# A change to a kernel

A Trainium2 kernel in raw Bass. Each change is traced through the code before it is run; then its result is given, and at the end why.

## The inputs

From the reference program:

~~~python
kernel_name = 'mk_gnn_ffn_d4_gnn_r32_2f7deb'
~~~

The reference program's inputs, by name, type and shape:

~~~text
x: float32 [625, 256]
src: int32 [10000]
dst: int32 [10000]
edge_type_2: int32 [10000]
L0_gnn_W_l: float32 [256, 256]
L0_gnn_W_r: float32 [256, 256]
L0_gnn_b_r: float32 [256]
L0_ffn_ln1_w: float32 [256]
L0_ffn_ln2_w: float32 [256]
L0_ffn_wq: float32 [256, 256]
L0_ffn_wk: float32 [128, 256]
L0_ffn_wv: float32 [128, 256]
L0_ffn_wo: float32 [256, 256]
L0_ffn_router_w: float32 [8, 256]
L0_ffn_w1: float32 [8, 682, 256]
L0_ffn_w2: float32 [8, 256, 682]
L0_ffn_w3: float32 [8, 682, 256]
L1_gnn_W_rel: float32 [2, 256, 256]
L1_gnn_b_rel: float32 [2, 256]
L1_gnn_W_ih: float32 [1024, 256]
L1_gnn_b_ih: float32 [1024]
L1_gnn_b_hh: float32 [1024]
L1_gnn_W1: float32 [128, 256]
L1_gnn_b1: float32 [128]
L1_gnn_W2: float32 [128, 128]
L1_gnn_b2: float32 [128]
L1_gnn_W3: float32 [256, 128]
L1_gnn_b3: float32 [256]
L1_ffn_gamma: float32 [256]
L1_ffn_beta: float32 [256]
L1_ffn_Wr: float32 [256, 8]
L1_ffn_br: float32 [8]
L1_ffn_W1: float32 [8, 256, 512]
L1_ffn_b1: float32 [8, 512]
L1_ffn_W2: float32 [8, 512, 256]
L1_ffn_b2: float32 [8, 256]
L2_gnn_W_u: float32 [8, 256]
L2_gnn_b_u: float32 [8]
L2_gnn_W_v: float32 [8, 256]
L2_ffn_router_w: float32 [8, 256]
L2_ffn_w1: float32 [8, 256, 256]
L2_ffn_b1: float32 [8, 256]
L2_ffn_w2: float32 [8, 256, 256]
L2_ffn_b2: float32 [8, 256]
L3_gnn_dWl1: float32 [3, 256, 256]
L3_gnn_dWr1: float32 [3, 256, 256]
L3_gnn_db1: float32 [3, 256]
L3_gnn_dWl2: float32 [3, 256, 256]
L3_gnn_dWr2: float32 [3, 256, 256]
L3_gnn_db2: float32 [3, 256]
L3_gnn_pool_w: float32 [3, 256]
L3_gnn_uWl1: float32 [2, 256, 256]
L3_gnn_uWr1: float32 [2, 256, 256]
L3_gnn_ub1: float32 [2, 256]
L3_gnn_uWl2: float32 [2, 256, 256]
L3_gnn_uWr2: float32 [2, 256, 256]
L3_gnn_ub2: float32 [2, 256]
L3_ffn_W1: float32 [256, 1024]
L3_ffn_b1: float32 [1024]
L3_ffn_Wg: float32 [1024, 8]
L3_ffn_bg: float32 [8]
L3_ffn_Wd: float32 [8, 1024, 256]
L3_ffn_bd: float32 [8, 256]
~~~

## The kernel

This version passes the check below. Parts that the changes do not touch are left out, as marked.

~~~python
from contextlib import ExitStack
import numpy as np
import concourse.bass as bass
from concourse import mybir
F32 = mybir.dt.float32
BF16 = mybir.dt.bfloat16
F16 = mybir.dt.float16
I32 = mybir.dt.int32
ALU = mybir.AluOpType
ACT = mybir.ActivationFunctionType
AX = mybir.AxisListType
N = 625
D = 256
E = 10000
TP = 125
NT = N // TP
# ... lines 17 to 30 left out
SLOTS = 128
# ... lines 32 to 42 left out
NTH = {L: j for j, L in enumerate(PICKS)}
def rounds(L, i):
    b = i % AHEAD[L]
    earlier = sum(len(range(b, BLOCKS[M], AHEAD[M])) for M in PICKS if M < L and b < AHEAD[M])
# ... lines 47 to 49 left out
    earlier = sum(len(range(b, BLOCKS[M], BUFFERS[M])) for M in BUFFERS if M < L and b < BUFFERS[M])
# ... lines 51 to 55 left out
class Fields:
    def __init__(self, *fields):
        self.at, self.size = {}, 0
        for name, width in fields:
            self.at[name] = (self.size, width)
            self.size += width
    def __call__(self, tensor, name, parts=128):
        a, w = self.at[name]
        return tensor[0:parts, a:a + w]
CONST = Fields(("ident", 128), ("ones", 128), ("iota", 626), ("cos", NT * 64), ("sin", NT * 64),
               ("causal", TP), ("before", TP), ("before8", 64), ("groups", 2 * NG), ("cummean", 3 * 313))
# ... lines 67 to 69 left out
COLS = Fields(("ln1_w", KD), ("ln2_w", KD), ("b_rel", 2 * KD), ("b_ih", 6), ("b_hh", 6), ("g_b1", 1), ("g_b2", 1),
# ... lines 71 to 77 left out
def build(nc, io, out):
    with ExitStack() as ctx:
# ... lines 80 to 83 left out
        const = sb("const", [128, CONST.size])
# ... lines 85 to 92 left out
        X = sb("X", [TP, NT, D])
        XN = sb("XN", [TP, NT, D])
        XWE = sb("XWE", [TP, NT, D + 1])
        ROOT = sb("ROOT", [TP, NT, D])
        XT = sb("XT", [128, KD, N])
        ST = sb("ST", [128, KD, N])
        AT = sb("AT", [TP, NT, N])
        MB = sb("MB", [128, NT * N])
        arena = sb("arena", [128, max(2 * NT * N, WG.size)])
        ring = sb("ring", [128, 2, SLOT0])
        HT = sb("HT", [128, 8 * N])
        col = sb("col", [TP, 256])
# ... lines 105 to 113 left out
        scratch = sb("scratch", [TP, 2 * NT * NX * NX])
# ... lines 115 to 119 left out
        PS = ctx.enter_context(nc.psum_tensor("PS", [128, 8, 512], F32))
        PF = PS[:, :, :].rearrange("p b n -> p (b n)")
        ident = CONST(const, "ident")
        ones = CONST(const, "ones")
# ... lines 124 to 131 left out
        chain = sem("chain")
# ... lines 133 to 141 left out
        scores_full, nmax_ready, probs_ready = sem("scores_full"), sem("nmax_ready"), sem("probs_ready")
        pt_full, pt_copied, y_out_full, y_taken = (sem(x) for x in ("pt_full", "pt_copied", "y_out_full", "y_taken"))
# ... lines 144 to 167 left out
        def view(tensor, at, parts, *shape):
            size = int(np.prod(shape))
            v = tensor[0:parts, at:at + size]
            if len(shape) == 2:
                v = v.rearrange("p (a b) -> p a b", a=shape[0])
            if len(shape) == 3:
                v = v.rearrange("p (a b c) -> p a b c", a=shape[0], b=shape[1])
            return v
        gate64 = view(scratch, 0, TP, 2, NT, NX * NX)
        nodes = view(MB, 0, TP, 3 * ET).bitcast(I32).rearrange("p (a e) -> p a e", a=3)
        nodef = view(MB, 3 * ET, TP, 3, ET)
        iota16 = view(MB, 6 * ET, TP, 313).bitcast(F16)
        src_hot = HT[0:TP, 0:GE * 313].bitcast(BF16).rearrange("p (q n) -> p q n", q=GE)
        dst_hot = HT[0:TP, GE * 313:GE * (313 + TP)].bitcast(BF16).rearrange("p (q n) -> p q n", q=GE)
        inside = view(HT, 2000, TP, NT, ET)
        local = view(HT, 2400, TP, NT, ET)
# ... lines 184 to 194 stand in the diff
        XH = view(HT, 0, TP, NT, NX * 33)
        ex = view(HT, NT * NX * 33, TP, 2, N)
        raw = [view(ring[:, b, :], 1100, TP, NT, N) for b in range(2)]
        turned_h = [view(arena, b * NT * N, TP, NT, N) for b in range(2)]
        sums_t = ROOT[0:33, :, :].rearrange("p t n -> p (t n)")[:, 0:N]
        zz = ST
        vcol = gate[:, 0]
        maskb = view(MB, 0, TP, NT, N)
        wn = col[:, 244:247]
        no_edge = col[:, 240:241]
        XL = {1: view(MB, 0, TP, 3, D), 2: view(MB, 768, TP, 2, D), 3: view(MB, 1280, TP, 1, D)}
        XLT = {1: view(MB, 1536, 128, KD, 313), 2: view(MB, 2162, 128, KD, 157)}
        SKIP = {0: view(ring[:, 0, :], 8 * D, TP, NT, D), 1: view(ring[:, 1, :], 8 * D, TP, 3, D)}
        PT = view(HT, 0, TP, NT, 313)
        BM = view(HT, NT * 313, TP, NT, 313)
        ADJ = {1: view(HT, 2 * NT * 313, TP, 3, 313), 2: view(HT, (2 * NT + 3) * 313, TP, 2, 157)}
# ... lines 211 to 213 left out
        ST2 = view(MB, 0, 128, KD, N)
        scoreb = scratch[:, 0:N]
        v02 = gate[:, 1]
        xt_of = {1: XT, 2: XT}
# ... lines 218 to 231 left out
        chosen = view(MB, 0, TP, 24).bitcast(BF16).rearrange("p (t e) -> p t e", e=NX)
        order = view(MB, 24, TP, NT + 1, NX)
        passed = view(MB, 72, TP, NT + 1, NX, 4)
        full = view(MB, 264, TP, NT + 1, NX)
        ahead8 = view(MB, 312, TP, NX, NX)
        ahead = view(MB, 376, TP, NX)
        skipped = view(MB, 384, TP, NX)
        place = view(MB, 392, TP, NT, NX)
        blk = view(MB, 432, TP, NT, NX)
        blk0 = view(MB, 472, TP, NT, NX)
        where_rows = view(MB, 752, TP, 4 * NT)
        in_block_rows = view(MB, 772, TP, 2 * NT * MOST)
        values_rows = view(MB, 942, TP, 2 * NT * MOST).bitcast(BF16)
        in_slot_rows = view(MB, 1112, TP, 2 * NT * SLOTS // 2).bitcast(BF16)
        ended_rows = view(MB, 1752, 1, (MOST - NX) * NX)
        share = view(MB, 1824, TP, NT)
# ... lines 248 to 250 left out
        xs_rows = {0: view(spare, 2 * NT * D, 128, 4, D), 1: view(spare, 2 * NT * D, 128, 4, D),
                   3: view(HT, 0, 128, 4, HID3)}
        xs = {0: [view(HT, 3 * M0 * SLOTS + b * D, 128, KD, SLOTS) for b in range(2)],
              1: [view(HT, 2 * M1 * SLOTS + b * D, 128, KD, SLOTS) for b in range(2)],
              3: [view(w0, b * HID3, 128, M3, SLOTS) for b in range(2)]}
        ST_flat = ST[:, :, :].rearrange("p k n -> p (k n)")
# ... lines 257 to 263 left out
        hidden_rows = ([view(w1, b * HID3, TP, HID3) for b in range(3)]
                       + [view(XWE[:, :, :].rearrange("p t n -> p (t n)"), 0, TP, HID3), view(MB, 1840, TP, HID3)])
        acted1 = [view(HT, b * M1 * SLOTS, 128, M1, SLOTS) for b in range(2)]
        gated = [view(HT, b * M0 * 128, 128, M0, SLOTS) for b in range(2)]
        swish = view(HT, 2 * M0 * 128, 128, M0, SLOTS)
# ... lines 269 to 271 left out
        def hot(L):
            return MB[0:TP, 512:512 + NT * PICKS[L] * NX].rearrange("p (t k e) -> p t k e", t=NT, k=PICKS[L])
        def picked(L):
            return MB[0:TP, 592:592 + 2 * NT * PICKS[L] * NX].rearrange("p (c t k e) -> p c t k e", c=2, t=NT, k=PICKS[L])
# ... lines 276 to 291 left out
        def _(pe):
# ... lines 293 to 303 left out
            def emptied():
                pe.wait_ge(act_free, n["a"])
                pe.wait_ge(dve_free, n["v"])
            def transposes(src, rows_=N, wait=True):
                ts = tiles(rows_)
                for part in (ts[:4], ts[4:]):
                    if not part:
                        continue
                    banks = dve_bank(), act_bank()
                    for t, c0, c in part:
                        if wait:
                            n["xn"] += 1
                            pe.wait_ge(xn_ready, n["xn"])
                        mm = [pe.transpose(PS[:, banks[k], c0 - part[0][1]:c0 - part[0][1] + c],
                                           src[0:c, t, k * 128:(k + 1) * 128], ident[0:c, 0:c]) for k in range(KD)]
                    mm[0].then_inc(dve_full, 1)
                    mm[1].then_inc(act_full, 1)
# ... lines 321 to 325 left out
            def sage_sums(adj, rows_, adj_tiles=False):
                ts = tiles(rows_)
                emptied()
                for t, c0, c in ts:
# ... lines 330 to 332 left out
                    for s, s0, sc in ts:
                        mm = pe.matmul(PS[0:c, bank, 0:D + 1], adj[0:sc, s, c0:c0 + c], XWE[0:sc, s, :],
# ... lines 335 to 349 left out
            def logits_turned(src_t, w, kk):
# ... lines 351 to 358 left out
                for t, c0, c in tiles(N):
                    mm = pe.transpose(PS[0:TP, bank, t * NX:(t + 1) * NX], combT[:, c0:c0 + c], ident[0:NX, 0:NX])
                mm.then_inc(dve_full, 1)
            def bias2(which):
                pe.wait_ge(comb_ready, which)
                for part in (range(4), range(4, 5)):
                    bank = act_bank()
                    for t in part:
                        mm = pe.transpose(PS[0:NX, bank, (t - part[0]) * TP:(t - part[0] + 1) * TP],
                                          comb[:, t, :], ident[0:TP, 0:TP])
# ... lines 369 to 385 left out
            def edges():
# ... lines 387 to 395 left out
                emptied()
                for t, c0, c in tiles(N):
                    root_tile(dve_bank(), XT, wv(w0, W0, "wl", KD), c0, c).then_inc(dve_full, 1)
                emptied()
                pe.wait_ge(ranges_ready, 1)
                for d in range(NT):
# ... lines 402 to 424 left out
                    for k in range(KD):
                        pe.matmul(PS[0:TP, 5 + d % 3, 0:D], XT[:, k, d * TP:(d + 1) * TP],
# ... lines 427 to 437 left out
            def layer0_attention():
                transposes(ROOT)
                emptied()
                wqkv = wv(w0, W0, "wqkv", KD)
                for t, c0, c in tiles(N):
                    bank = dve_bank()
                    for k in range(KD):
                        mm = pe.matmul(PS[0:c, bank, :], XT[:, k, c0:c0 + c], wqkv[:, k, :],
                                       start=(k == 0), stop=(k == KD - 1))
                    mm.then_inc(dve_full, 1)
                for t, c0, c in tiles(N):
                    pe.wait_ge(rope_ready, t + 1)
                    bank = dve_bank()
                    for k in range(3):
                        mm = pe.transpose(PS[:, bank, k * TP:(k + 1) * TP], qk[:, t, k * 128:(k + 1) * 128],
# ... lines 453 to 512 stand in the diff
                    mm.then_inc(dve_full, 1)
            def places(L):
                bank = dve_bank()
                pe.wait_ge(pattern_ready, 3)
                pe.wait_ge(chosen_ready, NTH[L] + 1)
                pe.matmul(PS[0:TP, bank, 0:(NT + 1) * NX], upper, chosen.rearrange("p t e -> p (t e)"),
                          start=True, stop=False)
                for t in range(NT):
                    later = NT - t
# ... lines 522 to 534 left out
            def turn_rows(L, i):
# ... lines 536 to 539 left out
                for k in range(KD):
                    mm = pe.transpose(PS[:, 7, k * 128:(k + 1) * 128], xs_rows[L][:, i % depth, k * 128:(k + 1) * 128],
                                      ident)
                mm.then_inc(xs_full[L], 1)
            def layer0_moe():
                transposes(ROOT)
                emptied()
                logits(XT, wv(w0, W0, "router", KD), KD)
                places(0)
                slot_table(0)
                emptied()
                def up(i):
# ... lines 552 to 558 left out
                    for bank, ms in enumerate(((0, 1), (2, 3), (4,))):
                        w = len(ms) * SLOTS
                        for j in range(2):
                            for m in ms:
                                at = j * w + (m - ms[0]) * SLOTS
                                for k in range(KD):
                                    mm = pe.matmul(PS[:, bank, at:at + SLOTS], both[:, j, k, m * 128:(m + 1) * 128],
# ... lines 566 to 590 left out
            def moe(L, blocks, floats1):
                hid = HT[:, 0:blocks * N].rearrange("p (m n) -> p m n", m=blocks)
                per = 2 * blocks
                with pe.Fori(0, NX // 2) as i:
                    for b in range(2):
# ... lines 596 to 598 left out
                        for half, (c0, c) in enumerate(HALVES):
# ... lines 600 to 618 left out
            def layer1_gnn():
                transposes(XN)
                emptied()
                w_rel = W1(w1, "w_rel").rearrange("p (r k n) -> p r k n", r=2, k=KD)
                for r in range(2):
                    feature_major(w_rel[:, r], KD, KD, XT)
                    pe.wait_ge(act_free, n["a"])
                    for t, c0, c in tiles(N):
                        bank = dve_bank()
                        root_tile(bank, ST, w_rel[:, r], c0, c).then_inc(dve_full, 1)
# ... lines 629 to 640 left out
                feature_major(wv(w1, W1, "w_ih", KD), KD, 6, ST)
                pe.wait_ge(cell_ready, 2)
                feature_major(wv(w1, W1, "w1", KD), KD, 1, XT)
                pe.wait_ge(act_free, n["a"])
                feature_major(wv(w1, W1, "w2", 1), 1, 1, ST[:, 0:1, :])
                pe.wait_ge(act_free, n["a"])
                for t, c0, c in tiles(N):
                    bank = dve_bank()
                    pe.matmul(PS[0:c, bank, 0:D], ST[:, 1, c0:c0 + c], W1(w1, "w3"), start=True,
                              stop=True).then_inc(dve_full, 1)
                emptied()
# ... lines 652 to 691 left out
            def layer2_gnn():
# ... lines 693 to 709 left out
                steps = NX * NT
# ... lines 711 to 718 left out
                def turn(n_):
                    q, pt = n_ % 2, 4 + 2 * (n_ % 2)
                    pe.wait_ge(gat_exp, n_ + 1)
                    if n_ >= 2:
                        pe.wait_ge(gat_pt, n_ - 1)
                    for s in range(NT):
                        at = pt * 512 + s * 128
                        mm = pe.transpose(PF[0:TP, at:at + TP], ex[:, q, s * TP:(s + 1) * TP], ident[0:TP, 0:TP])
                    mm.then_inc(gat_tr, 1)
                def output(h, sources):
                    if sources[0] == 0:
                        pe.wait_ge(gat_pt, (h + 1) * NT)
                        if h == NX - 1:
                            pe.wait_ge(raw_done, NX * NT)
                        elif h:
                            pe.wait_ge(gat_taken, h)
                    for s in sources:
                        for half, (c0, c) in enumerate(HALVES):
                            mm = pe.matmul(PS[0:33, sums_bank(h) + half, 0:c], XH[:, s, h * 33:(h + 1) * 33],
                                           turned_h[h % 2][:, s, c0:c0 + c], start=(s == 0), stop=(s == NT - 1))
                    if sources[-1] == NT - 1:
                        mm.then_inc(gat_full, 1)
# ... lines 741 to 925 left out
        def _(dve):
            n = {"v": 0, "chain": 0, "norm": 0}
            def link(ins):
                n["chain"] += 1
                ins.then_inc(chain, 1)
                dve.wait_ge(chain, n["chain"])
            def taken(ins):
                ins.then_inc(dve_free, 1)
# ... lines 934 to 943 left out
            def turned(pt):
                return PF[0:TP, pt * 512:pt * 512 + NT * 128].rearrange("p (k n) -> p k n", k=NT)[:, :, 0:TP]
# ... lines 946 to 988 left out
            def take_transposes(dst, rows_=N, scale=None, bias=None):
                ts = tiles(rows_)
                for part in (ts[:4], ts[4:]):
                    if not part:
                        continue
                    c0, c1 = part[0][1], part[-1][1] + part[-1][2]
                    b = bank()
                    if scale is None:
                        taken(dve.tensor_copy(dst[:, 0, c0:c1], PS[:, b, 0:c1 - c0]))
                    elif bias is None:
                        taken(dve.tensor_scalar(dst[:, 0, c0:c1], PS[:, b, 0:c1 - c0], scale[:, 0:1], None, ALU.mult))
                    else:
                        taken(dve.tensor_scalar(dst[:, 0, c0:c1], PS[:, b, 0:c1 - c0], scale[:, 0:1], bias[:, 0:1],
                                                ALU.mult, ALU.add))
# ... lines 1003 to 1012 left out
            def sage(rows_, level, first, finish):
                ts = tiles(rows_)
                rd = 80 + 8 * level
                for t, c0, c in ts:
# ... lines 1017 to 1020 left out
                    ins = dve.scalar_tensor_tensor(ROOT[0:c, t, :], PS[0:c, b, 0:D], col[0:c, rd + t:rd + t + 1],
# ... lines 1022 to 1077 left out
            def mix_rows(L):
                chained()
                for t in range(NT):
                    dve.wait_ge(mixed_in[t], 32 * (NTH[L] + 1))
                    for k in range(PICKS[L]):
                        ins = dve.scalar_tensor_tensor(X[:, t, :], mixed[L][:, t, k, :], mixes(L)[:, t, k:k + 1],
# ... lines 1084 to 1092 left out
            def routing(L):
# ... lines 1094 to 1149 left out
                link(dve.tensor_reduce(ahead, ahead8, AX.X, ALU.add))
                link(dve.scalar_tensor_tensor(skipped, ahead, NX - 1.0, e8, ALU.add, ALU.subtract))
                dve.tensor_tensor(blk0, full[:, 0:NT, :], every(e8), ALU.add)
                link(dve.scalar_tensor_tensor(blk, full[:, 0:NT, :], 1.0, every(skipped), ALU.min, ALU.mult))
                link(dve.tensor_tensor(blk, blk, blk0, ALU.add))
                for c, v in enumerate((place, blk)):
                    ins = dve.tensor_tensor(picked_[:, c], hot_, v.unsqueeze(2).broadcast_to([TP, NT, K, NX]), ALU.mult)
                link(ins)
                link(dve.tensor_reduce(where_, picked_.rearrange("p c t k e -> p c (t k) e"), AX.X, ALU.add))
# ... lines 1159 to 1168 left out
                e1 = CONST(const, "iota", 1)
# ... lines 1170 to 1173 left out
                link(dve.tensor_reduce(spill[:, 0:more], ended(L), AX.X, ALU.add))
                dve.tensor_scalar(spill_i[:, 0:more], spill[:, 0:more], NX - 1.0, None, ALU.min).then_inc(spill_ready, 1)
                b = bank()
                taken(dve.tensor_copy(table[:, 0:2 * blocks], PS[:, b, 0:2 * blocks]))
# ... lines 1178 to 1208 left out
            def edges():
# ... lines 1210 to 1214 left out
                dve.tensor_copy(iota16, CONST(const, "iota", TP))
                dve.memset(XWE[:, :, D:D + 1], 1.0)
# ... lines 1217 to 1222 left out
                for d in range(NT):
                    ins = dve.tensor_scalar(scratch[:, d * ET:(d + 1) * ET], local[:, d, :], 0.0, None, ALU.is_ge)
                link(ins)
                for d in range(NT):
                    dve.scalar_tensor_tensor(inside[:, d, :], local[:, d, :], float(TP),
                                             scratch[:, d * ET:(d + 1) * ET], ALU.is_lt,
                                             ALU.mult).then_inc(inside_ready, 1)
                dve.wait_ge(inside_ready, NT)
                for d in range(NT):
                    ins = dve.scalar_tensor_tensor(local[:, d, :], nodef[:, 2, :], float(TP), local[:, d, :],
                                                   ALU.mult, ALU.add)
                link(ins)
                for d in range(NT):
                    ins = dve.scalar_tensor_tensor(local[:, d, :], local[:, d, :], 1.0, inside[:, d, :],
# ... lines 1237 to 1245 left out
                dve.tensor_reduce(found, PS[0:1, 7, 0:NT * ET].rearrange("p (d g q) -> p d g q", d=NT, q=GE), AX.X,
                                  ALU.add).then_inc(dve_free, 4)
                dve.wait_ge(dve_free, 4)
                take_transposes(XT)
                link(dve.tensor_scalar(found, found, 0.0, None, ALU.is_gt))
                weights = CONST(const, "groups", 1).rearrange("p (a g) -> p a g", a=2)
                for j, v in enumerate((first, last)):
                    link(dve.tensor_tensor(v, found, weights[:, j:j + 1, :].broadcast_to([1, NT, NG]), ALU.mult))
                    link(dve.tensor_reduce(lim[:, j, :], v, AX.X, ALU.max))
# ... lines 1255 to 1281 left out
                dve.wait_ge(adj_copied, NT)
                dve.wait_ge(adj_copied_act, NT)
                for d in range(NT):
                    cut = slice(d * TP, (d + 1) * TP)
                    dve.tensor_tensor(AT[:, :, cut], A0T[:, :, cut], A1T[:, :, cut], ALU.add).then_inc(at_ready, 1)
            def layer0_gnn():
                dve.wait_ge(at_ready, NT)
                dve.wait_ge(root_ready, NT)
                sage(N, 0, True, add_to_x)
# ... lines 1291 to 1296 stand in the diff
                cos = CONST(const, "cos", TP).rearrange("p (t n) -> p t n", t=NT)
                sin = CONST(const, "sin", TP).rearrange("p (t n) -> p t n", t=NT)
                for t in range(NT):
                    b = bank()
                    src = PS[0:TP, b, 0:384].rearrange("p (h n) -> p h n", h=6)
                    r0 = rope[:, 0, :].rearrange("p (h n) -> p h n", h=6)
                    r1 = rope[:, 1, :].rearrange("p (h n) -> p h n", h=6)
                    def per_head(v, n0, n1):
                        return v[:, t, n0:n1].unsqueeze(1).broadcast_to([TP, 6, n1 - n0])
# ... lines 1306 to 1356 stand in the diff
                own_banks()
            def layer0_moe():
                rms_norm()
                dve.tensor_tensor(X[:, :, :], X[:, :, :], XN[:, :, :], ALU.add).then_inc(chain, 1)
                n["chain"] += 1
                take_transposes(XT, scale=COLS(cols, "ln2_w"))
                dve.memset(chosen[:, NT, :], 0.0)
                for b in range(2):
                    dve.memset(gated[b][:, M0 - 1, :], 0.0)
# ... lines 1366 to 1368 left out
                for i in range(BLOCKS[0]):
                    if i >= 2:
                        dve.wait_ge(ys_full[0], i - 1)
                    for bank, ms in enumerate(((0, 1), (2, 3), (4,))):
                        dve.wait_ge(silu_ready, 3 * i + bank + 1)
                        w, m = len(ms) * SLOTS, ms[0]
                        ins = dve.tensor_tensor(gated[i % 2][:, m:m + len(ms), :], swish[:, m:m + len(ms), :],
                                                PS[:, bank, w:2 * w].rearrange("p (m n) -> p m n", n=SLOTS), ALU.mult)
                        if bank == 2:
                            ins = dve.tensor_tensor(gated[i % 2][SPLIT:TAIL0, M0 - 1, :], swish[SPLIT:TAIL0, M0 - 1, :],
# ... lines 1379 to 1386 left out
            def layer1_gnn():
# ... lines 1388 to 1390 left out
                take_transposes(XT)
                for r in range(2):
                    for t in range(NT):
                        b = bank()
                        taken(dve.tensor_tensor(msg[r][:, t, 0:D], PS[0:TP, b, 0:D],
# ... lines 1396 to 1402 left out
                for k in range(KD):
                    dve.wait_ge(cell_tanh, k + 1)
                    dve.tensor_tensor(XT[:, k, :], lstm[:, 4 + k, :], ST2[:, k, :], ALU.mult).then_inc(cell_ready, 1)
                dve.wait_ge(x_biased, 1)
                add_and_measure()
            def layer1_moe():
# ... lines 1409 to 1411 left out
                take_transposes(XT, scale=COLS(cols, "gamma"), bias=COLS(cols, "beta"))
# ... lines 1413 to 1428 left out
                for t in range(NT):
                    b = bank()
                    taken(dve.tensor_tensor(X[:, t, :], X[:, t, :], PS[0:TP, b, 0:D], ALU.add))
                own_banks()
                mix_rows(1)
            def layer2_gnn():
                layer_norm(X, XN, True, measured=True)
                take_transposes(XT)
# ... lines 1437 to 1443 left out
                taken(dve.tensor_copy(vcol, PS[0:TP, b, 0:NT * NX].rearrange("p (t e) -> p t e", t=NT)))
# ... lines 1445 to 1452 left out
                out_h = scratch[:, 0:NT * 32]
                def masked(h, t):
                    if t == 0:
                        dve.wait_ge(u_full, h + 1)
                    dve.tensor_tensor_reduce(raw[h % 2][:, t, :], PF[0:TP, 0:N], maskb[:, t, :],
                                             1.0, -3.0e38, ALU.subtract, ALU.max,
# ... lines 1459 to 1470 left out
                def count_edges(s):
                    h, t, pt = s // NT, s % NT, 4 + 2 * (s % 2)
# ... lines 1473 to 1475 left out
                    dve.tensor_tensor(turned_h[h % 2][:, :, t * TP:(t + 1) * TP], turned(pt),
                                      AT[:, :, t * TP:(t + 1) * TP], ALU.mult).then_inc(gat_pt, 1)
                def normalise(h):
# ... lines 1479 to 1482 left out
                    link(dve.reciprocal(rden, den))
# ... lines 1484 to 1535 left out
            def layer3_gnn():
                layer_norm(X, XN, True, measured=True)
                score = col[:, 168:168 + NT]
                rank = col[:, 176:176 + NT]
                tie = [col[:, 184 + 8 * j:184 + 8 * j + NT] for j in range(2)]
                for i in range(3):
# ... lines 1542 to 1549 left out
                    def dot(t, c):
                        dve.tensor_tensor_reduce(scratch[0:c, (t % 2) * D:(t % 2 + 1) * D], ROOT[0:c, t, :], pw[0:c, :],
                                                 1.0, 0.0, ALU.mult, ALU.add, score[0:c, t:t + 1]).then_inc(chain, 1)
# ... lines 1553 to 1556 left out
                    link(dve.tensor_scalar(score, score, wn[:, i:i + 1], None, ALU.mult))
                    tanh_scores(score, i)
                    for t, c0, c in ts:
                        ins = dve.tensor_scalar(diag[:, t, :], ident[0:TP, 0:TP], score[:, t:t + 1], None, ALU.mult)
                    ins.then_inc(diag_ready, 1)
                    for t, c0, c in ts:
                        ins = dve.tensor_scalar(ROOT[0:c, t, :], ROOT[0:c, t, :], score[0:c, t:t + 1], None, ALU.mult)
                    link(ins)
                    for part in (ts[:4], ts[4:]):
                        if part:
                            c0, c1 = part[0][1], part[-1][1] + part[-1][2]
                            b = bank()
                            taken(dve.tensor_copy(scoreb[:, c0:c1], PS[0:TP, b, 0:c1 - c0]))
                    own_banks()
                    link(dve.memset(tie[0], 0.0))
                    for t, c0, c in ts:
                        dve.tensor_scalar(ST[0:c, 0, c0:rows_], scoreb[0:c, c0:rows_], score[0:c, t:t + 1], 0.0,
                                          ALU.is_gt, ALU.add, accum_out=rank[0:c, t:t + 1])
                        if c0:
                            dve.tensor_scalar(ST[0:c, 0, 0:c0], scoreb[0:c, 0:c0], score[0:c, t:t + 1], 0.0,
                                              ALU.is_ge, ALU.add, accum_out=tie[0][0:c, t:t + 1])
                        link(dve.scalar_tensor_tensor(ST[0:c, 1, 0:c], scoreb[0:c, c0:c0 + c], score[0:c, t:t + 1],
                                                      CONST(const, "before", TP)[0:c, 0:c], ALU.is_equal, ALU.mult,
                                                      accum_out=tie[1][0:c, t:t + 1]))
                    for t, c0, c in ts:
                        ins = dve.tensor_tensor(rank[0:c, t:t + 1], rank[0:c, t:t + 1], tie[0][0:c, t:t + 1], ALU.add)
                    link(ins)
                    for t, c0, c in ts:
                        ins = dve.tensor_tensor(rank[0:c, t:t + 1], rank[0:c, t:t + 1], tie[1][0:c, t:t + 1], ALU.add)
                    link(ins)
                    for t, c0, c in ts:
                        ins = dve.tensor_scalar(PT[0:c, t, 0:kept], CONST(const, "iota", TP)[0:c, 0:kept],
                                                rank[0:c, t:t + 1], None, ALU.is_equal)
                    ins.then_inc(perm_ready, 1)
                    for kt, k0, kc in ks:
                        b = bank()
                        taken(dve.tensor_copy(XL[i + 1][0:kc, kt, :], PS[0:kc, b, 0:D]))
# ... lines 1594 to 1598 left out
                for i in (1, 0):
                    ts = tiles(LEVELS[i])
                    for t, c0, c in ts:
                        skip = SKIP[i][0:c, t, :]
                        if c0 < LEVELS[3 if i else 1]:
                            b = bank()
                            taken(dve.tensor_tensor(skip, PS[0:c, b, 0:D], skip, ALU.add))
                            own_banks()
                        dve.tensor_scalar(ROOT[0:c, t, :], skip, 0.0, None, ALU.max).then_inc(xn_ready, 1)
                    take_transposes(ST, LEVELS[i])
                    if i:
                        for t, c0, c in ts:
                            b = bank()
                            taken(dve.tensor_tensor(XN[0:c, t, :], PS[0:c, b, 0:D],
# ... lines 1613 to 1617 left out
            def layer3_moe():
                dve.memset(chosen[:, NT, :], 0.0)
                layer_norm(X, XN, True, measured=True)
                take_transposes(XT)
# ... lines 1622 to 1635 left out
                for t in range(NT):
                    b = bank()
                    taken(dve.tensor_tensor(X[:, t, :], X[:, t, :], PS[0:TP, b, 0:D], ALU.add))
# ... lines 1639 to 1654 left out
        def _(act):
# ... lines 1656 to 1660 left out
            def take_transposes(dst, rows_=N, scale=None, bias=None):
                ts = tiles(rows_)
                for part in (ts[:4], ts[4:]):
                    if not part:
                        continue
                    c0, c1 = part[0][1], part[-1][1] + part[-1][2]
                    b = bank()
                    act.activation(dst[:, 1, c0:c1], PS[:, b, 0:c1 - c0], ACT.Identity,
                                   scale=1.0 if scale is None else scale[:, 1:2],
                                   bias=0.0 if bias is None else bias[:, 1:2]).then_inc(act_free, 1)
            def take_projected(rows_):
                for t, c0, c in tiles(rows_):
                    b = bank()
                    act.activation(XWE[0:c, t, 0:D], PS[0:c, b, 0:D], ACT.Copy).then_inc(act_free, 1)
            def feature_major(m_blocks, func, dst, bias):
                for m in range(m_blocks):
                    for c0, c in HALVES:
                        b = bank()
                        act.activation(dst(m)[:, c0:c0 + c], PS[:, b, 0:c], func, bias=bias(m)).then_inc(act_free, 1)
            def take_logits(name):
                for c0, c in HALVES:
                    b = bank()
                    act.activation(combT[:, c0:c0 + c], PS[0:NX, b, 0:c], ACT.Identity,
                                   bias=COLS(cols, name, NX)).then_inc(act_free, 1)
            def gating(L):
                act.wait_ge(logit_ready, L + 1)
                act.activation(gate[:, 1], gate[:, 1], ACT.Exp).then_inc(exp_ready, 1)
            def edges():
                take_transposes(XT)
                for d in range(NT):
                    act.wait_ge(adj_full, d + 1)
                    for r in range(2):
                        ins = act.activation(AR[r][:, 0:3, d * TP:(d + 1) * TP], PS[0:TP, 0:3, r * TP:(r + 1) * TP],
                                             ACT.Copy)
                    ins.then_inc(adj_copied_act, 1)
                    act.wait_ge(root_full, d + 1)
# ... lines 1697 to 1714 stand in the diff
                for i in range(BLOCKS[0] + 1):
                    if i < BLOCKS[0]:
                        for bank, ms in enumerate(((0, 1), (2, 3), (4,))):
                            act.wait_ge(pair_full, 3 * i + bank + 1)
                            w, m = len(ms) * SLOTS, ms[0]
                            if i:
                                act.wait_ge(pair_taken, 3 * (i - 1) + bank + 1)
                            ins = act.activation(swish[:, m:m + len(ms), :],
                                                 PS[:, bank, 0:w].rearrange("p (m n) -> p m n", n=SLOTS), ACT.Silu)
                            if bank == 2:
# ... lines 1725 to 1734 left out
            def layer1_gnn():
                take_transposes(XT)
                act.wait_ge(bsum_ready, 1)
                for r in range(2):
                    feature_major(KD, ACT.Relu, lambda m: ST[:, m, :],
                                  lambda m: COLS(cols, "b_rel")[:, r * KD + m:r * KD + m + 1])
                feature_major(KD, ACT.Identity, lambda m: ST[:, m, :], lambda m: 0.0)
                for m in range(6):
                    for c0, c in HALVES:
                        b = bank()
                        act.activation(lstm[:, m, c0:c0 + c], PS[:, b, 0:c], ACT.Tanh if m in (2, 3) else ACT.Sigmoid,
                                       bias=bsum[:, m:m + 1]).then_inc(act_free, 1)
# ... lines 1747 to 1751 left out
                feature_major(1, ACT.Relu, lambda m: ST[:, 0, :], lambda m: COLS(cols, "g_b1"))
                feature_major(1, ACT.Relu, lambda m: ST[:, 1, :], lambda m: COLS(cols, "g_b2"))
            def hidden(L, blocks, at):
                hid = HT[:, 0:blocks * N].rearrange("p (m n) -> p m n", m=blocks)
                act.sem_inc(hid_free[L], 4)
                with act.Fori(0, NX // 2) as i:
                    for b in range(2):
                        for half, (c0, c) in enumerate(HALVES):
                            for m in range(blocks):
                                ch = (b * 2 + half) * blocks + m
                                act.wait_ge(hid_full[L], i * (4 * blocks) + (ch + 1))
                                act.activation(hid[:, m, c0:c0 + c], PS[:, ch % 4, 0:c], ACT.Gelu,
                                               bias=ring[:, b, at + m:at + m + 1]).then_inc(hid_free[L], 1)
# ... lines 1765 to 1768 left out
            def layer1_moe():
                take_transposes(XT, scale=COLS(cols, "gamma"), bias=COLS(cols, "beta"))
                take_logits("l1_br")
                gating(1)
                for i in range(BLOCKS[1]):
                    if i >= 2:
                        act.wait_ge(ys_full[1], i - 1)
                    for m in range(M1):
                        act.wait_ge(act1_full, 2 * i + m // 2 + 1)
                        act.activation(acted1[i % 2][:, m, :],
                                       PS[:, 2 * (i % 2) + m // 2, m % 2 * SLOTS:(m % 2 + 1) * SLOTS], ACT.Gelu,
                                       bias=expert1[i % 7][:, SIZE1 - M1 + m:SIZE1 - M1 + m + 1]).then_inc(act1_taken, 1)
                turn_comb()
            def layer2_gnn():
                for d in range(NT):
                    for c0, c in ((0, 500), (500, 125)):
                        b = bank()
                        act.activation(maskb[:, d, c0:c0 + c], PS[0:TP, b, 0:c], ACT.Relu, scale=NEG,
                                       bias=no_edge).then_inc(act_free, 1)
                take_transposes(XT)
                for c0, c in HALVES:
                    b = bank()
                    act.activation(uT[:, c0:c0 + c], PS[0:NX, b, 0:c], ACT.Identity,
                                   bias=COLS(cols, "b_u", NX)).then_inc(act_free, 1)
                act.wait_ge(v_ready, 1)
                def scaled(s):
# ... lines 1795 to 1798 left out
                    act.activation(zz[0:TP, s % 2, :], raw[h % 2][:, t, :], ACT.Identity, scale=0.2,
                                   bias=v02[:, t, h:h + 1]).then_inc(z02_done, 1)
                def take_sums(h):
# ... lines 1802 to 1804 left out
                    for half, (c0, c) in enumerate(HALVES):
# ... lines 1806 to 1808 left out
                for s in range(NX * NT):
# ... lines 1810 to 1817 left out
                    act.activation(ex[:, s % 2, :], zz[0:TP, s % 2, :], ACT.Exp,
                                   bias=col[:, 200 + 8 * (h % 2) + t:201 + 8 * (h % 2) + t]).then_inc(gat_exp, 1)
                for h in (NX - 2, NX - 1):
                    take_sums(h)
            def layer2_moe():
                take_transposes(XT)
# ... lines 1824 to 1826 left out
            def layer3_gnn():
                for i in range(3):
                    rows_, kept = LEVELS[i], LEVELS[i + 1]
                    take_transposes(XT if i == 0 else XLT[i], rows_)
                    take_projected(rows_)
                    take_transposes(ST, rows_)
# ... lines 1833 to 1836 left out
                    act.activation(col[:, 216:216 + NT], col[:, 216:216 + NT], ACT.Exp,
                                   scale=-2.0).then_inc(tanh_out, 1)
# ... lines 1839 to 1892 left out
        def _(pool):
# ... lines 1894 to 1904 left out
            pool.tensor_tensor(upper, CONST(const, "before", TP), ident[0:TP, 0:TP], ALU.add).then_inc(pattern_ready, 1)
            pool.tensor_copy(ones16, ones[0:TP, 0:TP]).then_inc(pattern_ready, 1)
            pool.iota(number_i[:, 0:1], [[0, 1]], base=1, channel_multiplier=1).then_inc(numbered, 1)
# ... lines 1908 to 1956 left out
        def _(sp):
# ... lines 1958 to 1961 left out
            sp.dma_start(const[:, :], io["const"]).then_inc(const_in, 16)
# ... lines 1963 to 1998 left out
            def rows_out(L):
                copies = flat_rows[L].rearrange("(p t k) d -> p t k d", t=NT, k=2)
                for k in range(2):
                    for p0, p1 in ((0, 120), (120, TP)):
                        sp.dma_start(copies[p0:p1, :, k, :], ROOT[p0:p1, :, :]).then_inc(flat_out, 16)
            def rows_back(L):
# ... lines 2005 to 2007 left out
                for t in range(NT):
                    for p0, p1 in ((0, 120), (120, TP)):
                        sp.dma_start(mixed[L][p0:p1, t], back[p0:p1, t]).then_inc(mixed_in[t], 16)
# ... lines 2011 to 2059 left out
            for t in range(NT):
                sp.wait_ge(act_free, hidden_turned[t])
                for p0, p1 in ((0, 120), (120, TP)):
                    sp.dma_start(hidden_out[p0:p1, t, :], hidden_rows[t][p0:p1, :]).then_inc(flat_out, 16)
# ... lines 2064 to 2070 left out
            for t in range(NT):
                sp.wait_ge(layer_done, t + 1)
                for p0, p1 in ((0, 120), (120, TP)):
                    sp.dma_start(out[p0:p1, t, :], X[p0:p1, t, :]).then_inc(out_done, 16)
# ... lines 2075 to 2164 left out
~~~

## The check

Each version is built for the chip and then run in the instruction-level simulator with its race detector on. The run must end, and the outputs must be finite and agree with the reference within bounds. A version can fail by a data race, a semaphore race, a deadlock, NaN or inf, wrong values, a read of memory that it has not written, or a refusal by the build. The simulator fills memory that was never written with NaN and refuses most reads of bytes that still belong to an earlier tile.

## Change 1, to the kernel above

~~~diff
--- before.py
+++ after.py
@@ -184,11 +184,13 @@
         work = HT[0:1, 2800:2800 + 3 * NT * NG + 4 * NT]
         qkT = view(HT, 0, 128, 3, N)
         probs = view(HT, 3 * N, TP, 2, N)
-        pT = view(HT, 5 * N, TP, 2, NT, TP)
+        pT = [view(HT, 5 * N, TP, NT, 2 * TP), view(ST[:, :, :].rearrange("p k n -> p (k n)"), 0, TP, NT, 2 * TP)]
+        share_inv = view(HT, 7 * N, 128, 2 * TP)
         qk = view(MB, 0, TP, NT, 384)
-        vv = view(MB, NT * 384, TP, NT, 128)
+        vv = view(MB, NT * 384, TP, NT, 3, 64)
+        vv_flat = view(MB, NT * 384, TP, NT, 192)
         rope = view(ROOT[:, :, :].rearrange("p t n -> p (t n)"), 0, TP, 2, 384)
-        attn = XWE
+        ahead_mask = scratch[:, 0:N]
         msg = (XWE, ROOT)
         lstm = view(HT, 0, 128, 6, N)
         uT = combT
@@ -453,60 +455,53 @@
                                           ident[0:TP, 0:TP])
                     mm.then_inc(dve_full, 1)
                 emptied()
-                steps = [(h, t) for h in range(4) for t in range(NT)]
-                def scores(n_):
-                    h, t = steps[n_]
-                    p0, blk, base, keys = 64 * (h // 2), h % 2, (n_ % 2) * 2, (t + 1) * TP
-                    if n_ >= 2:
-                        pe.wait_ge(probs_ready, n_ - 1)
+                steps = [(t, g) for t in range(NT) for g in range(2)]
+                def scores(m, j):
+                    t, g = steps[m]
+                    keys = (t + 1) * TP
+                    if m:
+                        pe.wait_ge(probs_ready, 2 * (m - 1) + j + 1)
                     for c0, c1 in ((0, min(keys, 512)), (512, keys)):
-                        if c1 <= c0:
-                            continue
-                        diag_ = c1 > t * TP
-                        pe.matmul(PF[0:TP, base * 512 + c0:base * 512 + c1],
-                                  qkT[p0:p0 + 64, blk, t * TP:(t + 1) * TP], qkT[p0:p0 + 64, 2, c0:c1],
-                                  start=True, stop=not diag_)
-                        if diag_:
-                            d0 = max(t * TP, c0)
-                            mm = pe.matmul(PF[0:TP, base * 512 + d0:base * 512 + c1], ident[0:TP, 0:TP],
-                                           CONST(const, "causal", TP)[:, d0 - t * TP:c1 - t * TP],
-                                           start=False, stop=True)
+                        if c1 > c0:
+                            mm = pe.matmul(PF[0:TP, j * 1024 + c0:j * 1024 + c1],
+                                           qkT[64 * g:64 * g + 64, j, t * TP:(t + 1) * TP],
+                                           qkT[64 * g:64 * g + 64, 2, c0:c1], start=True, stop=True)
                     mm.then_inc(scores_full, 1)
-                def turn(n_):
-                    h, t = steps[n_]
-                    q, pt = n_ % 2, 4 + 2 * (n_ % 2)
-                    pe.wait_ge(probs_ready, n_ + 1)
-                    if n_ >= 2:
-                        pe.wait_ge(pt_copied, n_ - 1)
-                        pe.wait_ge(y_taken, n_ - 1)
+                def turn(m, j):
+                    t, g = steps[m]
+                    pe.wait_ge(probs_ready, 2 * m + j + 1)
+                    if m:
+                        pe.wait_ge(pt_copied, 2 * (m - 1) + j + 1)
                     for kb in range(t + 1):
-                        at = pt * 512 + kb * 128
-                        mm = pe.transpose(PF[0:TP, at:at + TP], probs[:, q, kb * TP:(kb + 1) * TP],
+                        bank, at = (4 + j, kb * 128) if kb < 4 else (7, j * 128)
+                        if kb == 4:
+                            pe.wait_ge(pt_copied, 2 * m + j)
+                        mm = pe.transpose(PS[0:TP, bank, at:at + TP], probs[:, j, kb * TP:(kb + 1) * TP],
                                           ident[0:TP, 0:TP])
                     mm.then_inc(pt_full, 1)
-                def output(n_):
-                    h, t = steps[n_]
-                    q, pt = n_ % 2, 4 + 2 * (n_ % 2)
-                    pe.wait_ge(pt_copied, n_ + 1)
+                def output(m):
+                    t, g = steps[m]
+                    pe.wait_ge(pt_copied, 2 * m + 2)
+                    if m:
+                        pe.wait_ge(y_taken, m)
                     for kb in range(t + 1):
-                        mm = pe.matmul(PS[0:TP, pt + 1, 256:320], pT[:, q, kb, :],
-                                       vv[:, kb, (h // 2) * 64:(h // 2 + 1) * 64],
-                                       start=(kb == 0), stop=(kb == t))
+                        mm = pe.matmul(PS[:, 6, 0:2 * TP], vv_flat[:, kb, 64 * g:64 * g + 128],
+                                       pT[m % 2][:, kb, :], start=(kb == 0), stop=(kb == t))
                     mm.then_inc(y_out_full, 1)
-                scores(0)
-                for n_ in range(len(steps) + 1):
-                    if n_ + 1 < len(steps):
-                        scores(n_ + 1)
-                    if n_ < len(steps):
-                        turn(n_)
-                    if n_ >= 1:
-                        output(n_ - 1)
-                pe.wait_ge(y_taken, len(steps))
-                transposes(attn, wait=False)
-                emptied()
+                scores(0, 0)
+                scores(0, 1)
+                for m in range(len(steps) + 1):
+                    for j in range(2):
+                        if m < len(steps):
+                            turn(m, j)
+                        if m + 1 < len(steps):
+                            scores(m + 1, j)
+                        if m and j == 0:
+                            output(m - 1)
                 wo = wv(w0, W0, "wo", KD)
                 for t, c0, c in tiles(N):
                     bank = dve_bank()
+                    pe.wait_ge(y_taken, len(steps) if bank == 6 else 2 * (t + 1))
                     for k in range(KD):
                         mm = pe.matmul(PS[0:c, bank, 0:D], XT[:, k, c0:c0 + c], wo[:, k, :],
                                        start=(k == 0), stop=(k == KD - 1))
@@ -1291,6 +1286,9 @@
                 chained()
                 link(dve.bn_stats(stats[:, NT - 1, :], X[:, NT - 1, :]))
             def layer0_attention():
+                dve.memset(ahead_mask[:, 0:N - TP], 0.0)
+                dve.tensor_copy(ahead_mask[:, N - TP:N], CONST(const, "causal", TP))
+                dve.memset(vv[:, :, 1, :], 1.0)
                 layer_norm(X, XN, False, measured=True)
                 rms_norm(normalised=True)
                 take_transposes(XT, scale=COLS(cols, "ln1_w"))
@@ -1306,51 +1304,57 @@
                     dve.tensor_tensor(r0, src, per_head(cos, 0, 64), ALU.mult)
                     dve.tensor_tensor(r1[:, :, 0:32], src[:, :, 32:64], per_head(sin, 0, 32), ALU.mult)
                     link(dve.tensor_tensor(r1[:, :, 32:64], src[:, :, 0:32], per_head(sin, 32, 64), ALU.mult))
-                    taken(dve.tensor_copy(vv[:, t, :], PS[0:TP, b, 384:512]))
+                    taken(dve.tensor_copy(vv[:, t, 0:3:2, :], PS[0:TP, b, 384:512].rearrange("p (g n) -> p g n", g=2)))
                     link(dve.tensor_tensor(qk[:, t, :], rope[:, 0, :], rope[:, 1, :], ALU.add))
                     dve.sem_inc(rope_ready, 1)
                 for t in range(NT):
                     b = bank()
                     taken(dve.tensor_copy(qkT[:, :, t * TP:(t + 1) * TP],
                                           PS[:, b, 0:375].rearrange("p (k n) -> p k n", k=3)))
-                steps = [(h, t) for h in range(4) for t in range(NT)]
+                steps = [(t, g) for t in range(NT) for g in range(2)]
                 mx = col[:, 160:162]
                 nmx = col[:, 162:164]
-                rsum = col[:, 164:166]
-                rinv = col[:, 166:168]
-                def row_max(s):
-                    h, t = steps[s]
-                    q, base, keys = s % 2, (s % 2) * 2, (steps[s][1] + 1) * TP
-                    dve.wait_ge(scores_full, s + 1)
-                    link(dve.tensor_reduce(mx[:, q:q + 1], PF[0:TP, base * 512:base * 512 + keys], AX.X, ALU.max))
-                    if s >= 2:
-                        dve.wait_ge(probs_ready, s - 1)
-                    dve.tensor_scalar(nmx[:, q:q + 1], mx[:, q:q + 1], -0.125, None,
-                                      ALU.mult).then_inc(nmax_ready, 1)
-                def take_turned(s):
-                    h, t = steps[s]
-                    q, pt = s % 2, 4 + 2 * (s % 2)
-                    dve.wait_ge(pt_full, s + 1)
-                    if s >= 2:
-                        dve.wait_ge(y_out_full, s - 1)
-                    dve.tensor_copy(pT[:, q, 0:t + 1, :], turned(pt)[:, 0:t + 1, :]).then_inc(pt_copied, 1)
-                def take_output(s):
-                    h, t = steps[s]
-                    q, pt = s % 2, 4 + 2 * (s % 2)
-                    dve.wait_ge(probs_ready, s + 1)
-                    link(dve.reciprocal(rinv[:, q:q + 1], rsum[:, q:q + 1]))
-                    dve.wait_ge(y_out_full, s + 1)
-                    dve.tensor_scalar(attn[:, t, h * 64:(h + 1) * 64], PS[0:TP, pt + 1, 256:320], rinv[:, q:q + 1],
-                                      None, ALU.mult).then_inc(y_taken, 1)
-                row_max(0)
-                for s in range(len(steps) + 1):
-                    if s + 1 < len(steps):
-                        row_max(s + 1)
-                    if s < len(steps):
-                        take_turned(s)
-                    if s >= 1:
-                        take_output(s - 1)
-                take_transposes(XT)
+                def row_max(m, j):
+                    t, g = steps[m]
+                    keys = (t + 1) * TP
+                    dve.wait_ge(scores_full, 2 * m + j + 1)
+                    score = PF[0:TP, j * 1024:j * 1024 + keys]
+                    link(dve.tensor_tensor_reduce(score, score, ahead_mask[:, N - keys:N], 1.0, -3.0e38, ALU.add, ALU.max,
+                                                  mx[:, j:j + 1]))
+                    if m:
+                        dve.wait_ge(probs_ready, 2 * (m - 1) + j + 1)
+                    dve.tensor_scalar(nmx[:, j:j + 1], mx[:, j:j + 1], -0.125, None, ALU.mult).then_inc(nmax_ready, 1)
+                def take_turned(m, j):
+                    t, g = steps[m]
+                    dve.wait_ge(pt_full, 2 * m + j + 1)
+                    if m >= 2:
+                        dve.wait_ge(y_out_full, m - 1)
+                    near = min(t + 1, 4)
+                    ins = dve.tensor_copy(pT[m % 2][:, 0:near, j * TP:(j + 1) * TP], turned(4 + j)[:, 0:near, :])
+                    if t == 4:
+                        ins = dve.tensor_copy(pT[m % 2][:, 4, j * TP:(j + 1) * TP], PS[0:TP, 7, j * 128:j * 128 + TP])
+                    ins.then_inc(pt_copied, 1)
+                def take_output(m):
+                    t, g = steps[m]
+                    at, sums = 64 * g, 64 - 64 * g
+                    y = PS[:, 6, 0:2 * TP]
+                    dve.wait_ge(y_out_full, m + 1)
+                    link(dve.reciprocal(share_inv[at:at + 64, :], y[sums:sums + 64, :]))
+                    for j in range(2):
+                        ins = dve.tensor_tensor(XT[64 * j:64 * j + 64, g, t * TP:(t + 1) * TP],
+                                                y[at:at + 64, j * TP:(j + 1) * TP],
+                                                share_inv[at:at + 64, j * TP:(j + 1) * TP], ALU.mult)
+                    ins.then_inc(y_taken, 1)
+                row_max(0, 0)
+                row_max(0, 1)
+                for m in range(len(steps) + 1):
+                    for j in range(2):
+                        if m < len(steps):
+                            take_turned(m, j)
+                        if m + 1 < len(steps):
+                            row_max(m + 1, j)
+                        if m and j == 0:
+                            take_output(m - 1)
                 for t in range(NT):
                     b = bank()
                     taken(dve.tensor_tensor(XN[:, t, :], XN[:, t, :], PS[0:TP, b, 0:D], ALU.add))
@@ -1697,18 +1701,15 @@
                     act.activation(ROOT[:, d, :], PS[0:TP, 5 + d % 3, 0:D], ACT.Copy).then_inc(root_ready, 1)
             def layer0_attention():
                 take_transposes(XT, scale=COLS(cols, "ln1_w"))
-                rsum = col[:, 164:166]
                 nmx = col[:, 162:164]
-                for s in range(4 * NT):
-                    q, base, keys = s % 2, (s % 2) * 2, (s % NT + 1) * TP
-                    act.wait_ge(nmax_ready, s + 1)
-                    if s >= 2:
-                        act.wait_ge(pt_full, s - 1)
-                        act.wait_ge(y_taken, s - 1)
-                    act.activation(probs[:, q, 0:keys], PF[0:TP, base * 512:base * 512 + keys], ACT.Exp,
-                                   bias=nmx[:, q:q + 1], scale=0.125,
-                                   accum_out=rsum[:, q:q + 1]).then_inc(probs_ready, 1)
-                take_transposes(XT)
+                for m, (t, g) in enumerate([(t, g) for t in range(NT) for g in range(2)]):
+                    keys = (t + 1) * TP
+                    for j in range(2):
+                        act.wait_ge(nmax_ready, 2 * m + j + 1)
+                        if m:
+                            act.wait_ge(pt_full, 2 * (m - 1) + j + 1)
+                        act.activation(probs[:, j, 0:keys], PF[0:TP, j * 1024:j * 1024 + keys], ACT.Exp,
+                                       bias=nmx[:, j:j + 1], scale=0.125).then_inc(probs_ready, 1)
             def layer0_moe():
                 take_transposes(XT, scale=COLS(cols, "ln2_w"))
                 gating(0)
~~~

### Trace

1. Hunks in order.
 - Views: `pT` becomes two buffers, one in HT at 5N and one in ST. `share_inv` is HT at 7N. `vv` becomes [V0 | ones | V1]. `ahead_mask` is scratch 0:N. `attn` goes.
 - PE attention: steps become (t, g) with two heads j. Scores use banks 0-1 and 2-3, turns use banks 4, 5 and 7, the output uses bank 6. The transposes of `attn` and one `emptied()` go. wo gains a `y_taken` wait.
 - DVE prologue: two memsets and a copy of the causal block.
 - DVE attention: mask addition in place in PSUM, a divide by a PSUM sum, direct writes to XT.
 - ACT: exp without `accum_out`; its `take_transposes(XT)` goes.

2. Spaces. HT has 8N = 5000 columns: qkT 0-1875, probs 1875-3125, pT[0] 3125-4375 (5·250 = 1250), share_inv 4375-4625. pT[1] needs 1250 and ST flat is 2·625 = 1250. `vv` is 1920-2880 of MB's 3125. `scratch` is 2·5·64 = 640 with `NX` 8, since `gate64` is two of NT·NX² and combT has NX rows; 625 fits. All fit, with no overlap among the views live together.

3. Head mapping. Old h used `p0 = 64 * (h // 2)`, `blk = h % 2`, so h = 2g+j. Feature h·64+d is block g, partition 64j+d after a transpose. New: `XT[64 * j:64 * j + 64, g, ...]`. This agrees.
 For g=0, `vv_flat[:, kb, 0:128]` is V0 then ones: y on partitions 0-63, sums on 64-127. For g=1 it is ones then V1: sums on 0-63, y on 64-127. `at, sums = 64 * g, 64 - 64 * g` matches both. The 64 ones columns copy the row sum to 64 partitions, so the division is per query column. The copy to `vv[:, t, 0:3:2, :]` fills slots 0 and 2, and the memset fills slot 1 before any reader.

4. Operand legality. `reciprocal` reads PSUM at partition 64 and writes SBUF at 0 (or the reverse). The product has one PSUM and one SBUF input, both starting at 64g, and output at 64j. The Trainium skill's hang rule concerns two SBUF inputs in different quadrants, so it does not apply; VectorE takes at most one PSUM tensor here. Output width is 250 fp32, under one bank. The mask step has one PSUM input, one SBUF input and an fp32 PSUM output; `masked` in layer 2 already shows the argument order of `tensor_tensor_reduce`.

5. Mask values. For t=0, `ahead_mask[:, 500:625]` is causal alone. For t=2, keys=375 gives columns 250-625: 250 zeros and the causal block. For t=4 all 625 are used. The maximum is taken after the addition, as before. `link` orders `mx` before `nmx`, and `nmax_ready` follows the in-place PSUM write, so ACT reads masked scores.

6. Does anything overwrite `scratch` between the prologue and `row_max`? `layer_norm` and `rms_norm` run in between. Their bodies are left out. The visible calls use bn_stats into `stats`, and rope uses ROOT. The printed part shows no write; the point stays open.

7. Score buffers. Issue order is scores(0,0), (0,1), then turn(0,0), scores(1,0), turn(0,1), scores(1,1), output(0) in the j=0 slot of m=1. The count 2m+j+1 matches the issue order. `scores(m, j)` waits `probs_ready` 2(m-1)+j+1, after ACT read those banks, and ACT came after DVE. `probs[:, j]` is rewritten only after `pt_full` 2(m-1)+j+1. No bank is shared there between engines at once.

8. Turns. Bank 4+j is rewritten after `pt_copied` 2(m-1)+j+1. Bank 7 is used only at t=4, m=8 and 9. turn(8,0) waits 16, turn(8,1) waits 17, turn(9,0) waits 18, turn(9,1) waits 19. Each is the whole preceding copy count, so PE never writes bank 7 while DVE reads it. The two copies at t=4 increment once on the later; VectorE's queue is strict FIFO.

9. Is there a cycle at m=8? PE: turn(8,0), scores(9,0), output(7), turn(8,1), scores(9,1). DVE: take_turned(8,0), row_max(9,0), take_output(7), take_turned(8,1), row_max(9,1). turn(8,0) needs `pt_copied` 16, from take_turned(7,1), in DVE's previous trip. scores(9,0) needs `probs_ready` 17, from `nmax_ready` 17, given in row_max(8,0) of trip 7. output(7) needs `y_taken` 7, from take_output(6), also trip 7. DVE's row_max(9,0) needs scores(9,0), issued before output(7). turn(8,1) needs `pt_copied` 17, which take_turned(8,0) gives at the head of the trip. The first trip waits only on row_max(0,·). In the last, output(9) needs `pt_copied` 20 and `y_taken` 9, both given. No cycle.

10. pT reuse: take_turned(m) waits `y_out_full` m-1, so output(m-2) has finished reading the same buffer. share_inv reuse: row_max links separate most take_outputs. Between take_output(8) and (9) no link stands, but `y_out_full` 10 follows output(9), which waits `y_taken` 9. Ordered.

11. wo. After output(9) PE has seen `pt_copied` 20 and `probs_ready` 20, so banks 0-5 and 7 are quiet; only bank 6 can still be read. `y_taken, len(steps) if bank == 6` covers it. XT columns of t need steps 2t and 2t+1, that is 2(t+1). Correct for t=4 as well, where it is 10. Before attention, `emptied()` covers older bank use, so the removed `emptied()` guards nothing left over. XT's older readers, the qkv matmuls, precede `dve_full`, which DVE waited on.

12. Counters. The removed transposes took two dve_bank and two act_bank turns on PE, with two takes on DVE and two on ACT; all go together. Totals of `y_taken` and `y_out_full` drop from 20 to 10. A left-out wait on the old total, or a fixed act_free count, would hang; none is printed, and `hidden_turned[t]` appears to be a recorded list.

13. Earlier holders of ST and of MB 1920-2880. DVE's memset follows sage, whose PE reads use AT and XWE. ST as `ST_flat` has left-out users in the mixture layer; a DMA prefetch into it during attention would race, and no printed line shows one. HT's later `gated` memset comes after DVE consumed wo's neighbours and PE's attention reads.

14. Weighing. Every printed handshake closes. The riskiest new access is the wo matmul into a bank and XT columns just used by DVE, closed by `pe.wait_ge(y_taken, len(steps) if bank == 6 else 2 * (t + 1))`. The open points include the unseen norms' use of `scratch` and unseen users of ST; the first would give wrong values. The forecast is a pass.

Verdict before the run: it passes the check (chance of passing: 75 in 100).

### Result

The version passed the check. It also gave the right result on a Trainium2 chip.

## Why change 1 passed

A near version failed with a data race:

~~~text
PsumBankConflict: PSUM bank conflict (core 0): PE WRITE(PS) and the earlier DVE READ(PS) both use PSUM bank 5, partitions 64-95, and nothing orders them: the earlier instruction is DVE instruction #444 and engine PE is only synchronized with DVE instructions through #443.
Prior Instruction I-4848 : DVE Reciprocal wait:S[y_out_full]>=7 out=[dt.float32@HT_set+4375:[[5000, 64], [1, 250]]] in=[dt.float32@PS_set+264960:[[4096, 64], [1, 250]]]  update:S[chain]++1
[cut]
~~~

From that version to this one (the hunks that bear on the fault; one other is left out):

~~~diff
--- before.py
+++ after.py
@@ -474,6 +474,8 @@
                         pe.wait_ge(pt_copied, 2 * (m - 1) + j + 1)
                     for kb in range(t + 1):
-                        at = (4 + 2 * j) * 512 + kb * 128
-                        mm = pe.transpose(PF[0:TP, at:at + TP], probs[:, j, kb * TP:(kb + 1) * TP],
+                        bank, at = (4 + j, kb * 128) if kb < 4 else (7, j * 128)
+                        if kb == 4:
+                            pe.wait_ge(pt_copied, 2 * m + j)
+                        mm = pe.transpose(PS[0:TP, bank, at:at + TP], probs[:, j, kb * TP:(kb + 1) * TP],
                                           ident[0:TP, 0:TP])
                     mm.then_inc(pt_full, 1)
@@ -481,8 +483,8 @@
                     t, g = steps[m]
                     pe.wait_ge(pt_copied, 2 * m + 2)
-                    if m >= 2:
-                        pe.wait_ge(y_taken, m - 1)
+                    if m:
+                        pe.wait_ge(y_taken, m)
                     for kb in range(t + 1):
-                        mm = pe.matmul(PS[:, 5 + 2 * (m % 2), 256:256 + 2 * TP], vv_flat[:, kb, 64 * g:64 * g + 128],
+                        mm = pe.matmul(PS[:, 6, 0:2 * TP], vv_flat[:, kb, 64 * g:64 * g + 128],
                                        pT[m % 2][:, kb, :], start=(kb == 0), stop=(kb == t))
                     mm.then_inc(y_out_full, 1)
@@ -1328,10 +1330,13 @@
                     if m >= 2:
                         dve.wait_ge(y_out_full, m - 1)
-                    dve.tensor_copy(pT[m % 2][:, 0:t + 1, j * TP:(j + 1) * TP],
-                                    turned(4 + 2 * j)[:, 0:t + 1, :]).then_inc(pt_copied, 1)
+                    near = min(t + 1, 4)
+                    ins = dve.tensor_copy(pT[m % 2][:, 0:near, j * TP:(j + 1) * TP], turned(4 + j)[:, 0:near, :])
+                    if t == 4:
+                        ins = dve.tensor_copy(pT[m % 2][:, 4, j * TP:(j + 1) * TP], PS[0:TP, 7, j * 128:j * 128 + TP])
+                    ins.then_inc(pt_copied, 1)
                 def take_output(m):
                     t, g = steps[m]
                     at, sums = 64 * g, 64 - 64 * g
-                    y = PS[:, 5 + 2 * (m % 2), 256:256 + 2 * TP]
+                    y = PS[:, 6, 0:2 * TP]
                     dve.wait_ge(y_out_full, m + 1)
                     link(dve.reciprocal(share_inv[at:at + 64, :], y[sums:sums + 64, :]))
~~~

The weakest place is PSUM bank sharing between PE's transposes and DVE's read of the output. In the near version the fifth transpose, at `(4 + 2 * j) * 512 + kb * 128` with `kb` 4 and `j` 0, starts bank 5. The output stood in `5 + 2 * (m % 2)`, which is bank 5 for even `m`. The message's reciprocal waits `y_out_full` 7, so it is `take_output(6)`. The PE write is likely `turn(8, 0)`: it waited for `probs_ready` 17 and `pt_copied` 15. DVE's part in both comes before that reciprocal: `take_turned(7, 0)` gives the copy count, and the last instruction of `row_max(8, 0)`, likely #443 and just before #444, releases the exp on ACT that gives `probs_ready` 17. Disjoint columns do not help. The rule, from the message and the Trainium skill's PSUM page, is bank by 32-partition quadrant.

Here `PS[:, 6, 0:2 * TP]` holds only outputs during the steps, and `pe.wait_ge(y_taken, m)` lets `output(m)` write only after `take_output(m - 1)` has read. The fifth transposes have bank 7, with `pe.wait_ge(pt_copied, 2 * m + j)` asking 16, 17, 18 and 19. The 17 and 19 keep head 1's transpose off the bank while DVE copies head 0's block from it.

The trace in hindsight. The forecast was right. Step 8 decided most of it: bank 7 is entered only after all earlier copies. Step 9 quotes the `y_taken` 7 wait of `output(7)` only to exclude a cycle; no step states that this wait keeps PE off bank 6 while DVE still reads the previous output, nor that a turn must keep out of the output bank or first have a wait that covers the output read there. Step 14 named another access as riskiest. Steps 6, 12 and 13 left open the norms' use of `scratch`, fixed counts elsewhere and other users of ST; the simulator pass with its race detector and the right result on the chip show no harm from them in those runs.

To carry over. When a change moves PE outputs and PE transposes among PSUM banks, list every bank each covers at the longest step, and for each bank that two engines touch find the wait following the other engine's last access, whatever the columns.
